# A change to a kernel

A Trainium2 kernel in raw Bass. Each change is traced through the code before it is run; then its result is given, and at the end why.

## The inputs

From the reference program:

~~~python
kernel_name = 'mk_lm_tower_d2_tok_ids512_r4_30dbb5'
~~~

The reference program's inputs, by name, type and shape:

~~~text
x: int32 [8, 500]
fside_BS_value: float32 [8, 500]
L0_tok_emb_table: float32 [15000, 128]
L0_tok_w_val: float32 [500, 128]
L0_tok_b_val: float32 [500, 128]
L0_tok_gamma_g: float32 [128]
L0_tok_beta_g: float32 [128]
L0_tok_gamma_v: float32 [128]
L0_tok_beta_v: float32 [128]
L0_attn_ln_gamma: float32 [128]
L0_attn_ln_beta: float32 [128]
L0_attn_Win: float32 [128, 128]
L0_attn_bin_: float32 [128]
L0_attn_Wout: float32 [128, 128]
L0_attn_bout: float32 [128]
L0_attn_Lambda_re: float32 [32, 64]
L0_attn_Lambda_im: float32 [32, 64]
L0_attn_Bmat: float32 [32, 64]
L0_attn_C_re: float32 [32, 64]
L0_attn_C_im: float32 [32, 64]
L0_attn_Dvec: float32 [32]
L0_ffn_Wr: float32 [128, 8]
L0_ffn_br: float32 [8]
L0_ffn_W1: float32 [8, 128, 512]
L0_ffn_b1: float32 [8, 512]
L0_ffn_W2: float32 [8, 512, 128]
L0_ffn_b2: float32 [8, 128]
L1_attn_Wq: float32 [128, 128]
L1_attn_bq: float32 [128]
L1_attn_Wk: float32 [128, 128]
L1_attn_bk: float32 [128]
L1_attn_Wv: float32 [128, 128]
L1_attn_bv: float32 [128]
L1_attn_Wo: float32 [128, 128]
L1_attn_bo: float32 [128]
L1_attn_samp_idx: int32 [2560]
L1_ffn_g1: float32 [128, 8]
L1_ffn_g2: float32 [8, 128, 8]
L1_ffn_W1: float32 [8, 8, 128, 256]
L1_ffn_b1: float32 [8, 8, 256]
L1_ffn_W2: float32 [8, 8, 256, 128]
L1_ffn_b2: float32 [8, 8, 128]
~~~

## The kernel

This version passes the check below. Parts that the changes do not touch are left out, as marked.

~~~python
from contextlib import ExitStack
import math
import concourse.bass as bass
from concourse import mybir
F32 = mybir.dt.float32
BF16 = mybir.dt.bfloat16
F16 = mybir.dt.float16
I32 = mybir.dt.int32
I16 = mybir.dt.int16
U32 = mybir.dt.uint32
U8 = mybir.dt.uint8
ALU = mybir.AluOpType
ACT = mybir.ActivationFunctionType
AX = mybir.AxisListType
D = 128
# ... lines 16 to 25 left out
MIDROW = 2048
MAGIC = 1.5 * 2.0 ** 23
H, DK, NSAMP = 8, 16, 2560
SPLIT = 5
class Ffn:
    def __init__(self, n, groups, experts, picks, hidden, wide, w1, b1, w2, b2):
        self.n, self.G, self.E, self.K = n, groups, groups * experts, picks
        self.HC = hidden // 128
        self.wide = wide
        self.names = w1, b1, w2, b2
        self.parts = [J * SPLIT, J * (B - SPLIT)] if n else [NT]
        self.part_blocks = [-(-t * R * picks // 128) for t in self.parts]
        self.blocks = sum(self.part_blocks)
        self.tiles = self.blocks + len(self.parts) * (self.E - 1)
        self.VE = len(self.parts) * self.E
        self.tab = self.tiles + 4 if n else self.tiles + 10
        self.turn_at = {self.turn_tile(n): n for n in range(2, self.blocks)}
        self.banks = self.E * NT // 512 or 1
        self.wcols = hidden + self.HC
        self.w1_at = 0 if n else W0_AT
        self.w2_at = self.w1_at + self.E * self.wcols
    def turn_tile(self, n):
        extra = n - self.part_blocks[0]
        return n - 2 if extra < 0 else self.part_blocks[0] - 2 - -4 * (extra + 1) // 3
    def blocks_for(self, tile):
        ends = 0
        for i, blocks in enumerate(self.part_blocks):
            ends += blocks
            if tile < ends + (i + 1) * (self.E - 1):
                return min(ends, tile - i * (self.E - 1) + 1)
U, RING = 4, 8
W0_AT = 24576
FFN = [Ffn(0, 1, 8, 2, 512, 8, "L0_ffn_W1", "L0_ffn_b1", "L0_ffn_W2", "L0_ffn_b2"),
       Ffn(1, 8, 8, 4, 256, 72, "L1_ffn_W1", "L1_ffn_b1", "L1_ffn_W2", "L1_ffn_b2")]
W2_EARLY = 16
A_AT = FFN[1].w2_at + W2_EARLY * 256
BIGC = FFN[1].w2_at + FFN[1].E * 256
TAB = FFN[1].tab
FIRST_TILES = FFN[1].part_blocks[0] + FFN[1].E - 1
COMBINE_AT, COMBINE_STEP = FIRST_TILES + 6, 4
FIRST_PICKS = 16 * SPLIT
BIAS_AT = 20
# ... lines 68 to 73 stand in the diff
    def __init__(self, eng, sem):
        self.eng, self.sem, self.n = eng, sem, 0
    def did(self, instruction):
        self.n += 1
        instruction.then_inc(self.sem, 1)
        return self.n
    def then(self, instruction):
        self.did(instruction)
        self.settle()
    def settle(self):
        self.eng.wait_ge(self.sem, self.n)
def bank_plan():
    plan = [("tokens", 0, "dve"), ("ssm", 0, "dve")]
    plan += [("lags", i, "dve") for i in range(4)] + [("zbias", 0, "dve")]
    for b in range(B + 1):
        plan += [("xT", b, "act")] * (b < B) + [("z", b - 1, "dve")] * (b > 0)
    for g in range(9):
        if g < 8:
            plan += [("conv", g, "act")]
        if g > 0:
            plan += [("convT", g - 1, "dve")]
    plan += [("yT", b, "act" if b % 2 else "dve") for b in range(B)]
    plan += [("out0", b, "act") for b in range(B)]
    for f in (0, 1):
        for b in range(B + 4) if f == 0 else ():
            plan += [("rT0", b, "act" if b % 2 else "dve")] * (b < B) + [("router0", b - 4, "dve")] * (b >= 4)
        plan += [(f"b1T{f}", 0, "dve")]
        plan += [(f"count{f}", 0, "dve")] + [(f"rank{f}", i, "dve") for i in range(FFN[f].banks)]
        plan += [(f"expert{f}", 0, "dve")]
        pairs = [p for b in range(B) for p in ((f"cT{f}", b, "act"), (f"bias{f}", b, "dve"))]
        for lo in (0, 7, 14) if f == 0 else ():
            some = pairs[lo:lo + 7]
            plan += [("skip", 0, "")] + some + [("skip", 0, "")] * (7 - len(some))
        plan += [(f"holder{f}", i, "dve") for i in range(len(FFN[f].parts))] + pairs * f
        if f == 0:
            plan += [("wT", 0, "dve"), ("cols", 0, "dve"), ("cnt", 0, "dve"), ("cntrow", 0, "dve")]
            plan += [("MT", 0, "dve"), ("outa", 0, "context")] + [(w, 0, "dve") for w in ("xsel", "qsel", "u")]
            plan += [("outa", 1, "context"), ("ss", 0, "act"), ("attT", 0, "dve"), ("xa", 0, "dve"), ("rT1", 0, "act")]
            plan += [("ctx", 0, "dve"), ("rT1", 1, "act"), ("outa", 2, "context")]
            for b in range(0, B, 2):
                plan += [("rT1", n, "act") for n in range(b, b + 2) if b] + [("router1", n, "dve") for n in range(b, b + 2)]
    return plan
def tower_kernel(nc, a, out):
# ... lines 117 to 128 left out
    with ExitStack() as ctx:
# ... lines 130 to 134 left out
        def sb(name, shape, dt=F32):
            return ctx.enter_context(nc.sbuf_tensor(name, shape, dt))
        xrows = nc.dram_tensor("xrows", (R * NT, D), F32)
        results = [nc.dram_tensor(f"results{n}", (tiles * 128, D), F32)
                   for n, tiles in enumerate((FFN[0].tiles, FIRST_TILES, FFN[1].tiles - FIRST_TILES))]
# ... lines 140 to 159 left out
        ids32 = early[0:NT, 0:R].bitcast(I32)
        ids32f = early[0:NT, 128:128 + R]
        val32 = early[0:NT, 256:256 + R]
        idsT = cst[:, 296:296 + NT].bitcast(I32)
# ... lines 164 to 181 left out
        itI = cst[:, 136:136 + KA + KB].bitcast(I32)
# ... lines 183 to 199 left out
        tileno_i = xbuf[:, 0:TAB].bitcast(I32)
        tokno = sb("tokno", [R, NT])
        holder = sb("holder", [128, HOLD], I32)
        ecolI = sb("ecolI", [128, 1], I32)
        ecol = sb("ecol", [128, 1])
        em8I = sb("em8I", [R, 8], I32)
# ... lines 206 to 209 left out
        table = sb("table", [1, 4 * TAB], U8)
        w0 = 2 * FFN[0].tab
        assert w0 % 16 == 0 and w0 + FFN[0].tab <= TAB
        tile_tables = [table[0:1, 0:w0], table[0:1, TAB:3 * TAB]]
        stage_tables = [table[0:1, w0:w0 + FFN[0].tab], table[0:1, 3 * TAB:4 * TAB]]
        place = [sb("place", [128, 4, NT], I32)] * 2
# ... lines 216 to 259 left out
        overs = [mask_views(0)["pick"][0:8, 0:FFN[0].tab // 2].bitcast(BF16), big[:, over_at:over_at + TAB // 2].bitcast(BF16)]
# ... lines 261 to 268 left out
        def slot_masks(f, g, part, engine):
            if f == 0:
                return {"dve": (0,), "pool": (1,), "act": (2, 3)}[engine]
# ... lines 272 to 274 left out
            return late[engine]
        def columns(c, part):
            if c.n == 0:
                return 0, HOLD
            first = sum(c.part_blocks[:part])
            return first, first + c.part_blocks[part]
# ... lines 281 to 289 left out
        wqT, wkT, wvT, woT = (take(128) for _ in range(4))
# ... lines 291 to 304 left out
        batch_row, chosen = take(1, 64), take(1, 64).bitcast(I32)
# ... lines 306 to 323 left out
        PHASES = ((0, 6), (6, B))
# ... lines 325 to 330 left out
        def early(what):
            return 5 * B + ("MT", "xsel", "qsel", "u", "ss", "attT", "xa", "ctx").index(what)
        SCALE = 1.0 / math.sqrt(DK)
        class Ring:
            def __init__(self, c):
                o = 128 * KEEP[1] if c.n else NT * D
                def take(n, w):
                    nonlocal o
                    r = [wide[:, o + w * i:o + w * i + w] for i in range(n)]
                    o += n * w
                    assert o <= 3 * NT * D
                    return r
                self.blocks = wide[:, 0:128 * KEEP[c.n]]
                self.w1 = take(U, c.wcols)
                o = max(o, 2 * NT * D)
                self.rows, self.hid = take(RING, 128), take(2, 128 * c.HC)
                self.res = take(RING, 128)
                self.res2 = [wide[:, o - 256 * n:o - 256 * n + 256].rearrange("p (o d) -> p o d", o=2) for n in range(RING // 2, 0, -1)]
        block = ctx.enter_context(nc.Block())
        def bank(n):
            return ps[:, n % 8, :]
        def wait_bank(eng, what, i=0):
            eng.wait_ge(S("bank_filled"), nfill[at[what, i]])
        def wait_evac(eng, what, i=0):
            n = at[what, i]
            eng.wait_ge(S("emptied_" + plan[n][2]), nth[n])
        def load_weights(eng, c):
            w1, b1, w2, _ = c.names
            g = "g e" if c.n else "e"
            src = a[w1].rearrange("g e d h -> (g e) d h") if c.n else a[w1]
            src2 = a[w2].rearrange("g e h d -> (g e) h d") if c.n else a[w2]
            w1v = big[:, c.w1_at:c.w1_at + c.E * c.wcols].rearrange("p (e w) -> p e w", e=c.E)
            w2v = big[:, c.w2_at:c.w2_at + c.E * c.HC * D].rearrange("p (e k d) -> p e k d", e=c.E, k=c.HC)
            hid = 128 * c.HC
            step = 8 if c.n else 4
            early = W2_EARLY if c.n else c.E
            for e in range(0, c.E, step):
                eng.dma_start(w1v[:, e:e + step, 0:hid], src[e:e + step].rearrange("e d h -> d e h")).then_inc(S(f"w{c.n}_ld"), 16)
                if e < early:
                    for i in range(e, e + step):
                        eng.dma_start(w2v[:, i], src2[i].rearrange("(k h) d -> h k d", k=c.HC)).then_inc(S(f"w{c.n}_ld"), 16)
# ... lines 372 to 388 stand in the diff
        def stored(c, tiles, u):
            return 16 * (len(range(u, tiles, RING)) + 1)
        def pick_of(n):
            b, i = n // 16, n % 16
            return i // J, J * b + i % J
        def store_rows(sp, c):
            sp.wait_ge(S(f"x{c.n + 1}_act"), B if c.n else B // 2)
            if c.n == 0:
                sp.wait_ge(S("x1_dve"), B // 2)
            for lo, hi in ((0, 112), (112, R)):
                sp.dma_start(xrows[:, :].rearrange("(p t) d -> p (t d)", p=R)[lo:hi], xbuf[lo:hi, :]).then_inc(S(f"x{c.n + 1}_st"), 16)
        def expert_dma(sp, c):
            p = f"f{c.n}_"
            if c.n:
                w2v = big[:, c.w2_at:c.w2_at + c.E * c.HC * D].rearrange("p (e k d) -> p e k d", e=c.E, k=c.HC)
                src2 = a[c.names[2]].rearrange("g e h d -> (g e) h d")
                sp.wait_ge(S("emptied_dve"), nth[at["outa", 1]])
                for i in range(W2_EARLY, c.E):
                    if i == (W0_AT - c.w2_at) // 256:
                        sp.wait_ge(S("f1_placed"), 1)
                    sp.dma_start(w2v[:, i], src2[i].rearrange("(k h) d -> h k d", k=c.HC)).then_inc(S("w1_late"), 16)
            ring = Ring(c)
            def pair(n):
                part = results[0] if c.n == 0 else results[1 if n < FIRST_TILES // 2 else 2]
                n -= FIRST_TILES // 2 if part is results[2] else 0
                return part[256 * n:256 * n + 256, :].rearrange("(o p) d -> p o d", p=128)
            def tiles(first_tile, count):
                for u in range(1, count, 2):
                    sp.wait_ge(S(p + "res_ready"), first_tile + (u + 3))
                    sp.dma_start(pair(first_tile // 2 + u // 2),
                                 ring.res2[u // 2]).then_inc(S(p + f"res_st{u - 1}"), 16)
            for i in range(c.tiles // RING):
                tiles(i * RING, RING)
            rest = c.tiles % RING
            tiles(c.tiles - rest, rest)
            for u in range(0, RING, 2):
                sp.wait_ge(S(p + f"res_st{u}"), 16 * (c.tiles // RING + (u < rest) + 1))
            sp.wait_ge(S(p + "w1_ready"), c.tiles + 5)
            sp.wait_ge(S(p + "hid_dve"), c.tiles + 3)
            sp.wait_ge(S(p + "hid_act"), c.tiles + 3)
            sp.sem_inc(S(p + "results_in"), 1)
        def expert_vector(dve, c, combine_pick):
            p, ring, v = f"f{c.n}_", Ring(c), nc.vector
            w1v = big[:, c.w1_at:c.w1_at + c.E * c.wcols]
            half = c.HC // 2
            hid = 128 * c.HC
            def stage(w1, u):
                v.tensor_copy(ring.w1[u % U], w1v[:, bass.ds(w1, c.wcols)]).then_inc(S(p + "w1_ready"), 1)
            def turn(n):
                kept = 128 * (n % KEEP[c.n])
                v.tensor_copy(ring.blocks[:, kept:kept + 128], ps[:, n % 2, 0:128]).then_inc(S(p + "blocks_in"), 1)
            def rectify(u):
                w = ring.w1[u % U]
                for k in range(half, c.HC):
                    last = v.tensor_scalar(ring.hid[u % 2][:, 128 * k:128 * k + 128], ps[:, 4 + u % 2, 128 * k:128 * k + 128],
                                           w[:, hid + k:hid + k + 1], 0.0, ALU.add, ALU.max)
                last.then_inc(S(p + "hid_dve"), 1)
# ... lines 446 to 465 stand in the diff
                        dve.wait_ge(S(p + "turned"), n + 1)
# ... lines 467 to 473 stand in the diff
            for i in range(0, c.tiles, RING):
                tiles(i, min(RING, c.tiles - i))
            words.free()
        def expert_scalar(act, c):
            p, ring, s = f"f{c.n}_", Ring(c), nc.scalar
            half, hid = c.HC // 2, 128 * c.HC
            def rectify(u):
                w = ring.w1[u % U]
                for k in range(half):
                    last = s.activation(ring.hid[u % 2][:, 128 * k:128 * k + 128], ps[:, 2 + u % 2, 128 * k:128 * k + 128],
                                        ACT.Relu, bias=w[:, hid + k:hid + k + 1])
                last.then_inc(S(p + "hid_act"), 1)
            act.sem_inc(S(p + "hid_act"), 2)
            act.sem_inc(S(p + "res_ready"), 2)
            for u in range(0, RING, 2):
                act.sem_inc(S(p + f"res_st{u}"), 16)
            act.wait_ge(S(p + "hid_filled"), 3)
            act.wait_ge(S(p + "w1_ready"), 3)
            rectify(0)
            def tiles(first_tile, count):
                for u in range(count):
                    act.wait_ge(S(p + "hid_filled"), first_tile + (u + 4))
                    rectify(u + 1)
                    act.wait_ge(S(p + "res_filled"), first_tile + (u + 3))
                    if u % 2 == 0:
                        act.wait_ge(S(p + f"res_st{u}"), first_tile * (16 // RING) + 16)
                    s.copy(ring.res[u], ps[:, 6 + u % 2, 0:D]).then_inc(S(p + "res_ready"), 1)
            for i in range(c.tiles // RING):
                tiles(i * RING, RING)
            tiles(c.tiles // RING * RING, c.tiles % RING)
        def expert_tensor(pe, c):
            p, ring, t = f"f{c.n}_", Ring(c), nc.tensor
            w2v = big[:, c.w2_at:c.w2_at + c.E * c.HC * D]
            def turn(u):
                t.transpose(ps[:, u % 2, 0:128], ring.rows[u % RING], ident).then_inc(S(p + "turned"), 1)
            def first(u, kept):
                turned = ring.blocks[:, bass.ds(kept, 128)]
                for k in range(c.HC):
                    last = t.matmul(ps[:, (2 if k < c.HC // 2 else 4) + u % 2, 128 * k:128 * k + 128], ring.w1[u % U][:, 128 * k:128 * k + 128],
                                    turned, start=True, stop=True)
                last.then_inc(S(p + "hid_filled"), 1)
            def second(w2, u):
                w = w2v[:, bass.ds(w2, c.HC * D)]
                for k in range(c.HC):
# ... lines 518 to 524 stand in the diff
            turn(0)
            pe.wait_ge(S("row_ld1"), 16 + earlier_rows(c, 1))
            turn(1)
            pe.wait_ge(S(p + "w1_ready"), 3)
            pe.wait_ge(S(p + "blocks_in"), 1)
            first(0, 0)
# ... lines 531 to 537 stand in the diff
                        pe.wait_ge(S(f"row_ld{n % RING}"), 16 * (n // RING) + 16 + earlier_rows(c, n))
                        pe.wait_ge(S(p + "blocks_in"), n - 1)
                        turn(n)
# ... lines 541 to 550 stand in the diff
        def attention_dma(sp):
            sp.wait_ge(S("emptied_dve"), nth[at["cntrow", 0]])
            every = stack[6 * DK:SROWS].rearrange("p w o h t -> p w (o h t)")
            sp.dma_start(every[:, 0, :].rearrange("p (n t) -> p n t", t=R),
                         onesb[0:1, 0:R].unsqueeze(1).broadcast_to([1, 2 * H * J, R])).then_inc(S("mask_in"), 16)
            sp.dma_start(every[:, 1, :].rearrange("p (n t) -> p n t", t=L),
                         maskrow.unsqueeze(1).broadcast_to([1, 2 * H, L])).then_inc(S("mask_in"), 16)
            def store_part(b, n, ready):
                sp.wait_ge(S(ready), b + 1)
                sp.dma_start(ap(parts_d, (b * 6 + n) * D * L, [[L, D], [3 * D * L, 2], [1, L]]),
                             parts[:, :, n, :]).then_inc(S(f"part{n + 1}_st"), 16)
            def load_part(b, n):
                sp.wait_ge(S(f"part{n + 1}_st"), 16 * (b + 1))
                for w, order in enumerate((q_parts, k_parts)):
                    for g in range(6):
                        if order[g] == n:
                            sp.dma_start(stack[DK * g:DK * g + DK, w, b % 2].rearrange("p h t -> p (h t)"),
                                         ap(parts_d, (b * 6 + w * 3 + n) * D * L, [[H * L, DK], [1, H * L]])
                                         ).then_inc(S(f"stack{b % 2}"), 16)
            for b in range(B):
                sp.wait_ge(S("xa_ready"), b + 1)
                sp.dma_start(ap(xattn, b * L * D, [[D, R], [R * D, J], [1, D]]), x[:, J * b:J * b + J, :]).then_inc(S("xa_st"), 16)
                store_part(b, 0, "part1_ready")
                store_part(b, 1, "part2_ready")
                if b >= 2:
                    sp.wait_ge(S("scores_filled"), len(GROUPS) * (b - 1))
                load_part(b, 0)
                store_part(b, 2, "parts_ready")
                load_part(b, 1)
                load_part(b, 2)
        @block.sync
        def _(sp):
            def load(dst, src, sem):
                sp.dma_start(dst, src).then_inc(S(sem), 16)
            load(ids32[:, :], a["x"].rearrange("b (j p) -> (b j) p", p=R), "ld_ids")
            load(val32[:, :], a["fside_BS_value"].rearrange("b (j p) -> (b j) p", p=R), "ld_ids")
            load(wv, a["L0_tok_w_val"].rearrange("(j p) d -> p j d", p=R), "ld_wv")
            load(bv, a["L0_tok_b_val"].rearrange("(j p) d -> p j d", p=R), "ld_wv")
            for q, n in enumerate(["Lambda_re", "Lambda_im", "C_re", "C_im", "Bmat"]):
                for r in range(2):
                    load(ssm5[:, q, r, :], a["L0_attn_" + n], "ld_ssm")
            sp.wait_ge(S("dskip_zero"), 1)
            load(dskip[KA - 1:KA, :], a["L0_attn_Dvec"].rearrange("(o n) -> o n", o=1), "ld_ssm")
            for q, n in enumerate(["gamma_g", "beta_g", "gamma_v", "beta_v"]):
                load(rows[:, q, :], a["L0_tok_" + n].partition_broadcast(R), "ld_val")
            load(wsm[:, 0, :], a["L0_attn_Win"], "ld_w")
            load(wsm[:, 1, :], a["L0_attn_Wout"], "ld_w")
            load(lnc[:, 0:1], a["L0_attn_ln_gamma"].rearrange("(d o) -> d o", o=1), "ld_w")
            load(lnc[:, 1:2], a["L0_attn_ln_beta"].rearrange("(d o) -> d o", o=1), "ld_w")
            load(rowv[:, 0, :], a["L0_attn_bin_"].rearrange("(o d) -> o d", o=1), "ld_w")
            load(bias3[:, 0:D], a["L0_attn_bout"].partition_broadcast(3), "ld_bias")
            load(bias3[:, D:2 * D], a["L1_attn_bo"].partition_broadcast(3), "ld_bias")
            load(bias3[:, 2 * D:], a["L0_ffn_br"].partition_broadcast(3), "ld_bias")
            load(wr[:, 0, 0:8], a["L0_ffn_Wr"], "ld_router")
            load(wr[:, 1, 0:8], a["L1_ffn_g1"], "ld_router")
            load(wr[:, 1, 8:72].rearrange("p (g e) -> p g e", g=8), a["L1_ffn_g2"].rearrange("g d e -> d g e"), "ld_router")
            load(b1r[0:32, 0, :], a["L0_ffn_b1"].rearrange("e (k h) -> (e k) h", k=4), "ld_router")
            load(b1r[:, 1, :], a["L1_ffn_b1"].rearrange("g e (k h) -> (g e k) h", k=2), "ld_router")
            load(b2[0:8, 0, :], a["L0_ffn_b2"], "ld_router")
            load(b2[:, 1, :], a["L1_ffn_b2"].rearrange("g e d -> (g e) d"), "ld_router")
# ... lines 611 to 621 left out
            for w, n in enumerate("qkvo"):
                load(wraw[:, w, :], a["L1_attn_W" + n].rearrange("(h d) i -> d h i", h=H) if w < 2 else a["L1_attn_W" + n], "ld_attn")
                load(arow[:, w, :], a["L1_attn_b" + n].rearrange("(o d) -> o d", o=1), "ld_attn")
            load(sidx.bitcast(I32), a["L1_attn_samp_idx"].rearrange("(p s) -> p s", p=128), "ld_attn")
# ... lines 626 to 636 left out
        @block.gpsimd
        def _(pool):
# ... lines 639 to 649 left out
            for col, top, bot in ((0, math.pi / 2, 0.0), (1, 0.0, -math.pi / 2), (2, math.pi / 2, math.pi)):
                me.then(gp.memset(alpha[0:64, col:col + 1], top))
# ... lines 652 to 658 left out
            me.did(gp.iota(tokno[:, :].bitcast(I32), pattern=[[1, NT]], base=-MIDROW, channel_multiplier=NT))
# ... lines 660 to 682 left out
            me.did(gp.iota(i500.bitcast(I32), pattern=[[1, L]], base=0, channel_multiplier=0))
            me.did(gp.iota(batch_row.bitcast(I32), pattern=[[0, 1]], base=0, channel_multiplier=1))
# ... lines 685 to 689 left out
            for f in (0, 1):
                c = FFN[f]
                q = f"f{f}_"
# ... lines 693 to 710 left out
                for j in range(c.blocks):
                    if j == c.part_blocks[0]:
                        wait_evac(pool, f"holder{f}", 1)
                    if j >= RING:
                        pool.wait_ge(S(q + "turned"), j - RING + 1)
                    gp.indirect_dma_start(ring.rows[j % RING], None, xrows[:, :],
                                          bass.IndirectOffsetOnAxis(ap=holder[:, j:j + 1], axis=0)
                                          ).then_inc(S(f"row_ld{j % RING}"), 16)
# ... lines 719 to 725 left out
                if f:
                    pool.wait_ge(S(q + "turned"), c.blocks)
                    for u in range(0, RING, 2):
# ... lines 729 to 786 left out
        @block.vector
        def _(dve):
# ... lines 789 to 821 left out
            def route(c, me, dve):
                f, m = c.n, mask_views(c.n)
                TT, TS = v.tensor_tensor, v.tensor_scalar
                q = f"f{f}_"
# ... lines 826 to 834 left out
                def top(src, hot, n, best, index):
# ... lines 836 to 851 left out
                if f == 0:
                    me.did(v.tensor_copy(m["rest"][:, 0:256], m["lg"]))
                    top(lg, oh[0], 1, small(0, 1), small(2, 1))
                    without(lg, oh[0], flat)
                    top(lg, oh[1], 1, small(1, 1), small(2, 1))
# ... lines 857 to 870 left out
                else:
                    le = m["le"].rearrange("p (g e t) -> p g e t", g=8, e=8)
                    tmp = m["tmp"].rearrange("p (g e t) -> p g e t", g=8, e=8)
                    top(lg, oh[0], 1, small(0, 1), small(12, 1))
                    without(lg, oh[0], flat)
                    top(lg, oh[1], 1, small(1, 1), small(13, 1))
# ... lines 877 to 882 left out
                    top(rest, eh[0], 2, small(4, 2), small(14, 2))
                    without(rest, eh[0], flat)
                    top(rest, eh[1], 2, small(6, 2), small(16, 2))
# ... lines 886 to 929 left out
                wait_bank(dve, f"count{f}")
                pc = bank(at[f"count{f}", 0])
                last_block = ncol[0:c.VE, :]
                me.did(TS(last_block, pc[0:c.VE, 128:129], 127.0, 1.0 / 128.0, ALU.add, ALU.mult))
                if f:
                    me.did(v.tensor_copy(begin[:, 1:c.E], pc[0:R, 0:c.E - 1]))
                    emptied(TS(begin[:, c.E + 1:c.VE], pc[0:R, c.E:c.VE - 1], 128.0 * c.part_blocks[0], None, ALU.add))
                else:
                    emptied(v.scalar_tensor_tensor(begin[:, 1:c.E], tileno[0:R, 1:c.E], float(SPAN), pc[0:R, 0:c.E - 1], ALU.mult, ALU.add))
                me.settle()
                me.then(TS(last_block, last_block, 127.0 / 256.0, MAGIC, ALU.subtract, ALU.add))
                me.then(TS(last_block, last_block, MAGIC, 1.0, ALU.subtract, ALU.max))
                TS(overs[f], tileno[0:c.VE, 0:c.tab], ecol[0:c.VE, :], last_block, ALU.subtract, ALU.is_ge).then_inc(S(q + "counted"), 1)
                dve.wait_ge(S("emptied_dve"), nth[at[f"count{f}", 0]])
                ne = c.E // c.banks
                for i in range(c.banks):
                    wait_bank(dve, f"rank{f}", i)
                    w = slice(ne * NT * i, ne * NT * (i + 1))
                    slots = m["slot"].bitcast(I16)[:, 0:c.E * NT] if f else m["slot"]
                    lo = 0
                    for n, part in enumerate(c.parts):
                        at_ = c.E * n + ne * i
                        last = TT(out=slots[:, w].rearrange("p (e t) -> p e t", t=NT)[:, :, lo:lo + part],
                                  in0=bank(at[f"rank{f}", i])[0:R, 0:ne * NT].rearrange("p (e t) -> p e t", t=NT)[:, :, lo:lo + part],
                                  in1=begin[:, at_:at_ + ne].unsqueeze(2).broadcast_to([R, ne, part]), op=ALU.add)
                        lo += part
                        if lo < NT:
                            me.did(last)
                    emptied(last)
                wait_bank(dve, f"expert{f}")
                tab = c.tab
                one, block, wrap, second = (m["tmp"][0:1, tab * n:tab * n + tab] if f else
                                            (m["tmp"][0:1, 0:tab] if n == 0 else m["rest"][0:1, tab * n - tab:tab * n]) for n in range(4))
                emptied(TS(one, bank(at[f"expert{f}", 0])[0:1, 0:tab], float(c.VE - 1), None, ALU.min))
                dve.wait_ge(S("emptied_dve"), nth[at[f"expert{f}", 0]])
                keep = float(KEEP[f])
                numbers = tileno[0:1, 0:tab]
                tiles_ = tile_tables[f].rearrange("o (t w) -> o t w", w=2)
                me.did(TT(out=block, in0=numbers, in1=one, op=ALU.subtract))
                if f:
                    me.then(TS(second, one, float(c.E), None, ALU.is_ge))
# ... lines 971 to 980 stand in the diff
                        me.then(TT(out=m["tmp"], in0=flat(oh[k]), in1=S_, op=ALU.mult))
                        me.then(v.tensor_reduce(out=sm[:, k, :], in_=m["tmp"].rearrange("p (e t) -> p t e", t=NT), axis=AX.X, op=ALU.add))
                else:
                    s4 = S_.bitcast(I16)[:, 0:2048].rearrange("p (g e t) -> p g e t", g=8, e=8)
                    w16, rest16 = m["tmp"].bitcast(I16)[:, 0:2048], m["rest"].bitcast(I16)[:, 0:512]
                    for i in range(2):
                        hot_g = hotb[:, 256 * i:256 * i + 256].rearrange("p (g t) -> p g t", g=8).unsqueeze(2).broadcast_to([R, 8, 8, NT])
                        me.then(TT(out=w16.rearrange("p (g e t) -> p g e t", g=8, e=8), in0=s4, in1=hot_g, op=ALU.mult))
                        me.then(TT(out=w16[:, 0:1024], in0=w16[:, 0:1024], in1=w16[:, 1024:2048], op=ALU.add))
                        me.then(TT(out=w16[:, 0:512], in0=w16[:, 0:512], in1=w16[:, 512:1024], op=ALU.add))
                        me.then(TT(out=rest16[:, 256 * i:256 * i + 256], in0=w16[:, 0:256], in1=w16[:, 256:512], op=ALU.add))
                    rest = rest16.rearrange("p (i e t) -> p i e t", i=2, e=8)
                    for j in range(2):
                        me.then(TT(out=v4("pick", 2), in0=eh[j], in1=rest, op=ALU.mult))
                        for i in range(2):
                            me.then(v.tensor_reduce(out=sm[:, 2 * i + j, :], in_=v4("pick", 2)[:, i].rearrange("p e t -> p t e"),
                                                    axis=AX.X, op=ALU.add))
                of, within = sm[:, 4:4 + c.K, :], sm[:, 8:8 + c.K, :]
                if f:
                    experts = of.rearrange("p (i j) t -> p j i t", i=2)
                    groups_first = sm[:, 8:10, :]
                    lo = J * SPLIT
                    me.did(TS(groups_first[:, :, 0:lo], sm[:, 12:14, 0:lo], 8.0, 72.0, ALU.mult, ALU.add))
                    me.then(TS(groups_first[:, :, lo:], sm[:, 12:14, lo:], 8.0, 72.0 + c.E - 1 - FIRST_TILES, ALU.mult, ALU.add))
                    for j in range(2):
                        me.did(TT(out=experts[:, j], in0=groups_first, in1=sm[:, 14 + 2 * j:16 + 2 * j, :], op=ALU.add))
                    me.settle()
                else:
                    me.then(TS(of, sm[:, 0:c.K, :], (SPAN - 1) / 2.0, 1.0 / SPAN, ALU.subtract, ALU.mult))
                    me.then(TS(of, of, MAGIC, None, ALU.add))
                    me.then(TS(of, of, MAGIC, None, ALU.subtract))
                    me.then(v.scalar_tensor_tensor(sm[:, 0:c.K, :], of, -float(SPAN), sm[:, 0:c.K, :], ALU.mult, ALU.add))
                me.then(v.scalar_tensor_tensor(place[f][0:R, 0:c.K, :], of, 128.0, sm[:, 0:c.K, :], ALU.mult, ALU.add))
                me.then(TS(of, sm[:, 0:c.K, :], 63.5, 1.0 / 128.0, ALU.subtract, ALU.mult))
                me.then(TS(of, of, MAGIC, None, ALU.add))
                me.then(TS(of, of, MAGIC, None, ALU.subtract))
                v.scalar_tensor_tensor(within, of, -128.0, sm[:, 0:c.K, :], ALU.mult, ALU.add).then_inc(S(q + "placed"), 1)
                hot_slot, hot_tile, _ = hot_views(f)
                dve.wait_ge(S(q + "placed"), 1)
                def take_holder(part):
                    lo, hi = columns(c, part)
# ... lines 1022 to 1071 left out
            def attention_weights(me, dve):
                dve.wait_ge(S("ld_attn"), 16 * 9)
                dve.wait_ge(S("aconst_ready"), 1)
                me.did(v.tensor_copy(i500, i500.bitcast(I32)))
                me.did(v.tensor_copy(qk_bias.rearrange("p w (d h) -> p w d h", h=H), arow[:, 0:2, :].rearrange("p w (h d) -> p w d h", h=H)))
                me.did(v.tensor_reduce(out=own8, in_=ident.rearrange("p (d h) -> p h d", h=H), axis=AX.X, op=ALU.add))
                me.then(v.tensor_copy(batch_row, batch_row.bitcast(I32)))
# ... lines 1079 to 1081 left out
                me.then(v.tensor_copy(sidf, sidx.bitcast(I32)))
# ... lines 1083 to 1193 left out
            def take_u(dve, ph):
                lo, n = phase(ph)
                first = uz.offset + (72 if ph == 0 else 64) * PHASES[ph][0]
                take_piece(dve, "u", ph, lambda p: v.tensor_copy(
                    bass.AP(tensor=uz.tensor, offset=first, ap=[list(uz.ap[0]), [72, n // H], [1, H]]),
# ... lines 1199 to 1269 left out
            def add_context(b):
# ... lines 1271 to 1273 left out
                row = bank(at["outa", i])[0:R, D * k:D * k + D].unsqueeze(1).broadcast_to([R, J, D])
                me.did(TT(out=hv, in0=row, in1=hv, op=ALU.add))
# ... lines 1276 to 1287 left out
            me.then(v.tensor_copy(tokno[:, :], tokno[:, :].bitcast(I32)))
# ... lines 1289 to 1448 left out
            for f in (0, 1):
                c = FFN[f]
                q = f"f{f}_"
# ... lines 1452 to 1473 left out
                w1v = big[:, c.w1_at:c.w1_at + c.E * c.wcols].rearrange("p (e w) -> p e w", e=c.E)
                emptied(v.tensor_copy(w1v[:, :, 128 * c.HC:], bank(at[f"b1T{f}", 0])[:, 0:c.E * c.HC].rearrange("p (e k) -> p e k", e=c.E)))
# ... lines 1476 to 1483 left out
                else:
                    inside = len([n for n in range(c.tiles - COMBINE_AT) if n % COMBINE_STEP])
# ... lines 1486 to 1496 left out
        @block.scalar
        def _(act):
# ... lines 1499 to 1508 left out
            def normalize(n, b, src, dst, done):
                act.wait_ge(S("scales_ready"), n + 1)
                for t in range(J * b, J * b + J):
                    last = s.activation(dst[:, t, :], src[:, t, :], ACT.Identity, bias=shift[:, t:t + 1], scale=rs[:, t:t + 1])
# ... lines 1513 to 1526 left out
            for b in range(B):
                for t in range(J * b, J * b + J):
                    last = s.activation(vw[:, t, :], bvg[:, t % J, :], ACT.Identity, scale=val_root[:, t:t + 1])
# ... lines 1530 to 1552 left out
            for f in (0, 1):
# ... lines 1554 to 1574 left out
                hot_slot, _, far = hot_views(f)
                for g, (part, k, b) in enumerate(hot_groups(c)):
# ... lines 1577 to 1579 left out
                    for j in masks:
                        t = J * b + j
                        me.did(s.activation(far[:, g % 2, j - J // 2], tileno[0:R, 0:128], ACT.Abs, bias=sm[:, 8 + k, t:t + 1], scale=-1.0))
                    me.settle()
                    s.activation(hot_slot[:, g % 2, masks[0]:], far[:, g % 2, masks[0] - J // 2:], ACT.Relu, bias=ones[0:R, 0:1],
                                 scale=-1.0).then_inc(S(f"f{f}_hot_slot_act"), 1)
# ... lines 1586 to 1591 left out
                if f == 0:
# ... lines 1593 to 1595 left out
                    for b in range(B):
# ... lines 1597 to 1601 left out
                        s.activation(xbar[:, b:b + 1], p[:, 0:1], ACT.Identity, scale=1.0 / NSAMP).then_inc(S("front_read"), 1)
                        p = front_bank(b, 2)
                        me.then(s.activation(kcol[:, b:b + 1], p[:, 0:1], ACT.Identity, bias=bcol[:, 1:2]))
                        s.activation(kcol[:, b:b + 1], kcol[:, b:b + 1], ACT.Identity, bias=bcol[:, 1:2], scale=-1.0
                                     ).then_inc(S("front_read"), 1)
                        act.wait_ge(S("front_read"), 5 * b + 3)
                        if 2 <= b < B - 1:
                            for i in range(J * FFN[0].K):
# ... lines 1610 to 1612 left out
                                s.activation(got[n % 8][0:R, :], got[n % 8][0:R, :], ACT.Identity,
                                             scale=gate[0][:, k, tile:tile + 1]).then_inc(S("weighted"), 1)
# ... lines 1615 to 1627 left out
                    for stage in range(2):
                        n = phase(stage)[1]
                        act.wait_ge(S("nmx_ready"), stage + 1)
                        p = early_bank("ss") if stage == 0 else bank(at["ss", 0])
                        last = s.activation(att[0:n, :], p[0:n, 0:L], ACT.Exp, bias=nmx[0:n, :], scale=SCALE, accum_out=asum[0:n, :])
                        if stage == 0:
# ... lines 1634 to 1644 left out
        @block.tensor
        def _(pe):
# ... lines 1647 to 1684 left out
            def attention_products():
# ... lines 1686 to 1742 left out
                turn("rT1", "x2_act", 1, 0)
                wait_evac(pe, "xa")
                filled(products_ctx(use("ctx"), 1))
                turn("rT1", "x2_act", 2, 1)
# ... lines 1747 to 1844 left out
            def turn(what, ready, n, b):
# ... lines 1846 to 1850 left out
            for b in range(B + 1):
                if b < B:
                    turn("xT", "x0_ready", b + 1, b)
# ... lines 1854 to 1882 left out
            def bias_row(p, at_, times, wide):
                t.matmul(p[0:R, 0:times * wide], onesb[0:3, 0:R], bias3b[:, at_:at_ + wide].unsqueeze(1).broadcast_to([3, times, wide]),
# ... lines 1885 to 1893 left out
            for f in (0, 1):
                c = FFN[f]
                q = f"f{f}_"
# ... lines 1897 to 1910 left out
                if f == 0:
                    for b in range(B + 4):
                        if b < B:
                            turn("rT0", "x1_dve" if b % 2 else "x1_act", b // 2 + 1, b)
                        if b >= 4:
                            scored(b - 4)
                else:
                    for b in range(0, B, 2):
                        for n in (b, b + 1) if b else ():
                            turn("rT1", "x2_act", n + 1, n)
# ... lines 1921 to 1923 left out
                filled(t.transpose(p[:, 0:c.E * c.HC], b1r[0:c.E * c.HC, f, :], ident[0:c.E * c.HC, 0:c.E * c.HC]))
                pe.wait_ge(S(q + "counted"), 1)
                p = use(f"count{f}")
# ... lines 1927 to 1936 left out
                filled(t.matmul(p[0:1, 0:c.tab], onesb[0:c.VE, 0:1], overs[f], start=True, stop=True))
                hot_slot, hot_tile, _ = hot_views(f)
# ... lines 1939 to 1954 left out
                for g, (part, k, group_batch) in enumerate(hot_groups(c)):
# ... lines 1956 to 1958 left out
                    first = g == (c.K * SPLIT if part else 0)
                    last_one = g == (groups if part or f == 0 else c.K * SPLIT) - 1
                    if f and first:
# ... lines 1962 to 1967 left out
                    for j in range(J):
                        last = t.matmul(kept[:, 0:hi - lo], hot_slot[:, g % 2, j], hot_tile[:, g % 2, j, 0:hi - lo],
                                        start=first and j == 0, stop=last_one and j == J - 1)
# ... lines 1971 to 1987 left out
                pe.wait_ge(S(q + "res_ready"), c.tiles + 2)
                pe.wait_ge(S(q + "hid_dve"), c.tiles + 3)
                pe.wait_ge(S(q + "hid_act"), c.tiles + 3)
# ... lines 1991 to 1997 left out
_OUTS = [((8, 500, 128), 'float32')]
def kernel(**inputs):
# ... lines 2000 to 2005 left out
    for name in inputs:
        arr = _np.ascontiguousarray(inputs[name])
        arrays[f"in_{name}_dram"] = arr
        args[name] = nc.dram_tensor(f"in_{name}_dram", arr.shape, _mybir.dt.from_np(arr.dtype), kind="ExternalInput").ap()
    shape, dtype = _OUTS[0]
    out = nc.dram_tensor("out_0_dram", shape, _mybir.dt.from_np(_np.dtype(dtype)), kind="ExternalOutput").ap()
# ... lines 2012 to 2014 left out
~~~

## The check

Each version is built for the chip and then run in the instruction-level simulator with its race detector on. The run must end, and the outputs must be finite and agree with the reference within bounds. A version can fail by a data race, a semaphore race, a deadlock, NaN or inf, wrong values, a read of memory that it has not written, or a refusal by the build. The simulator fills memory that was never written with NaN and refuses most reads of bytes that still belong to an earlier tile.

## Change 1, to the kernel above

~~~diff
--- before.py
+++ after.py
@@ -68,6 +68,8 @@
 HOLD = 128
 SPAN = 16384
 KEEP = {0: 32, 1: 67}
+PE_WORDS_AT = 3
+DVE_WORDS_AT = 2
 def ap(t, offset, dims):
     return bass.AP(tensor=t, offset=offset, ap=[list(d) for d in dims])
 class Steps:
@@ -372,17 +374,21 @@
         def weight_loads(c):
             return c.E // (8 if c.n else 4) + (W2_EARLY if c.n else 8)
         class Words:
-            def __init__(self, engine, p, count, tops):
-                self.engine, self.tops = engine, tops
-                self.regs = [engine.alloc_register(f"{p}word{n}") for n in range(count)]
-            def load(self, row, at_, count):
-                self.engine.reg_load(self.regs[0:count], row[0:1, at_:at_ + count])
-            def value(self, n, which, scale):
-                word = self.engine.snap(self.regs[n], min_val=0, max_val=max(self.tops))
-                word = nc.s_assert_within(word, 0, self.tops[which], skip_runtime_bounds_check_because="the tables hold clipped numbers")
-                return word * scale
+            def __init__(self, engine, p, table, tiles):
+                self.engine, self.table, self.tiles = engine, table.bitcast(I32), tiles
+                self.count = table.shape[-1] * RING // (4 * tiles)
+                self.sets = [[engine.alloc_register(f"{p}word{k}_{n}") for n in range(self.count)] for k in range(2)]
+            def load(self, turn):
+                at_ = turn * self.count
+                self.engine.reg_load(self.sets[turn % 2], self.table[0:1, at_:at_ + self.count])
+            def value(self, tile, byte, scale, top):
+                per = 4 * self.count // RING
+                word, bit = divmod(8 * (tile % RING * per + byte), 32)
+                reg = self.engine.snap(self.sets[tile // RING % 2][word])
+                field = (reg >> bit if bit else reg) & 255
+                return nc.s_assert_within(field * scale, 0, top * scale, skip_runtime_bounds_check_because="the tables hold clipped numbers")
             def free(self):
-                for r in self.regs:
+                for r in self.sets[0] + self.sets[1]:
                     self.engine.free_register(r)
         def earlier_rows(c, u):
             return 16 * len(range(u % RING, FFN[0].blocks, RING)) if c.n else 0
@@ -446,20 +452,19 @@
             dve.sem_inc(S(p + "w1_ready"), 2)
             dve.sem_inc(S(p + "hid_dve"), 2)
             dve.wait_ge(S(f"w{c.n}_ld"), 16 * weight_loads(c))
-            words = Words(dve, p, RING, (c.E - 1, KEEP[c.n] - 1))
-            words.load(tile_tables[c.n], 0, RING)
+            words = Words(dve, p, stage_tables[c.n], c.tab)
+            words.load(0)
             dve.wait_ge(S("bank_filled"), nfill[at[f"holder{c.n}", len(c.parts) - 1]])
             stage(0, 0)
             dve.wait_ge(S(p + "turned"), 1)
             v.tensor_copy(ring.blocks[:, 0:128], ps[:, 0, 0:128]).then_inc(S(p + "blocks_in"), 1)
-            stage(words.value(2, 0, c.wcols), 1)
+            stage(words.value(1, 0, c.wcols, c.E - 1), 1)
             dve.wait_ge(S(p + "turned"), 2)
             v.tensor_copy(ring.blocks[:, 128:256], ps[:, 1, 0:128]).then_inc(S(p + "blocks_in"), 1)
-            stage(words.value(4, 0, c.wcols), 2)
+            stage(words.value(2, 0, c.wcols, c.E - 1), 2)
             dve.wait_ge(S(p + "hid_filled"), 3)
             rectify(0)
             def tiles(first_tile, count):
-                words.load(stage_tables[c.n], first_tile, count)
                 for u in range(count):
                     if first_tile + u in c.turn_at:
                         n = c.turn_at[first_tile + u]
@@ -467,7 +472,12 @@
                         turn(n)
                     dve.wait_ge(S(p + "hid_filled"), first_tile + (u + 4))
                     rectify(u + 1)
-                    stage(words.value(u, 0, c.wcols), u + 3)
+                    if u == DVE_WORDS_AT and first_tile + RING < c.tiles:
+                        words.load(first_tile // RING + 1)
+                    if first_tile + u + 3 < c.tiles:
+                        stage(words.value(first_tile + u + 3, 0, c.wcols, c.E - 1), u + 3)
+                    else:
+                        stage(0, u + 3)
                     n = first_tile + u - COMBINE_AT
                     if c.n and n >= 0 and n % COMBINE_STEP:
                         combine_pick(n - n // COMBINE_STEP - 1)
@@ -518,7 +528,8 @@
                     last = t.matmul(ps[:, 6 + u % 2, 0:D], ring.hid[u % 2][:, 128 * k:128 * k + 128],
                                     w[:, D * k:D * k + D], start=k == 0, stop=k == c.HC - 1)
                 last.then_inc(S(p + "res_filled"), 1)
-            words = Words(pe, p, 2 * RING, (c.E - 1, KEEP[c.n] - 1))
+            words = Words(pe, p, tile_tables[c.n], c.tab)
+            words.load(0)
             pe.sem_inc(S(p + "hid_filled"), 2)
             pe.sem_inc(S(p + "res_filled"), 2)
             pe.wait_ge(S("row_ld0"), 16 + earlier_rows(c, 0))
@@ -531,7 +542,6 @@
             if c.n:
                 pe.wait_ge(S("w1_late"), 16 * (c.E - W2_EARLY))
             def tiles(first_tile, count):
-                words.load(tile_tables[c.n], 2 * first_tile, 2 * count)
                 for u in range(count):
                     if first_tile + u in c.turn_at:
                         n = c.turn_at[first_tile + u]
@@ -541,10 +551,12 @@
                     if first_tile + u + 1 < c.tiles:
                         pe.wait_ge(S(p + "blocks_in"), c.blocks_for(first_tile + u + 1))
                     pe.wait_ge(S(p + "w1_ready"), first_tile + (u + 4))
-                    first(u + 1, words.value(2 * u + 1, 1, 128))
+                    first(u + 1, words.value(first_tile + u + 1, 1, 128, KEEP[c.n] - 1))
                     pe.wait_ge(S(p + "hid_dve"), first_tile + (u + 3))
                     pe.wait_ge(S(p + "hid_act"), first_tile + (u + 3))
-                    second(words.value(2 * u, 0, c.HC * D), u)
+                    second(words.value(first_tile + u, 0, c.HC * D, c.E - 1), u)
+                    if u == PE_WORDS_AT and first_tile + RING < c.tiles:
+                        words.load(first_tile // RING + 1)
             for i in range(0, c.tiles, RING):
                 tiles(i, min(RING, c.tiles - i))
             words.free()
@@ -971,10 +983,10 @@
                     me.did(TT(out=block, in0=block, in1=second, op=ALU.add))
                     me.then(v.scalar_tensor_tensor(one, second, -float(c.E), one, ALU.mult, ALU.add))
                 me.did(v.tensor_copy(tiles_[:, :, 0], one))
-                me.did(v.tensor_copy(stage_tables[f][:, 0:tab - 3], one[:, 3:tab]))
+                me.did(v.tensor_copy(stage_tables[f], one))
                 me.settle()
                 me.then(TS(wrap, block, keep, -keep, ALU.is_ge, ALU.mult))
-                me.then(TT(out=tiles_[:, 0:tab - 1, 1], in0=block[:, 1:tab], in1=wrap[:, 1:tab], op=ALU.add))
+                me.then(TT(out=tiles_[:, :, 1], in0=block, in1=wrap, op=ALU.add))
                 S_ = m["slot"]
                 if f == 0:
                     for k in range(2):
~~~

### Trace

1. Hunks, in order.
- Two constants appear: `PE_WORDS_AT = 3`, `DVE_WORDS_AT = 2`.
- `Words` now holds an I32 view of a byte table and two register sets. It extracts bytes by shift and mask.
- `expert_vector` uses `stage_tables[c.n]`, with `words.load(0)` ahead of the loop and later loads at u == 2. The last `stage` calls take 0.
- `expert_tensor` gets `words.load(0)` before its first wait, with later loads at u == 3. The indices become absolute tile numbers.
- `route` writes `stage_tables[f]` unshifted, and byte 1 of `tiles_` unshifted.
- No semaphore increment or wait is added or removed. PSUM banks are untouched.

2. Sizes. J = 4, NT = 32 and R = 125 follow from the 500-row output and `FIRST_PICKS`.
- FFN 0: one part of 32, ceil(8000/128) = 63 blocks, 70 tiles, tab 80.
- FFN 1: parts 20 and 12, 79 + 47 = 126 blocks, tiles 126 + 2·63 = 252, tab 256. So TAB = 256 and `table` has 1024 bytes.
- Views: `w0` = 160. `tile_tables` are bytes 0–159 and 256–767; `stage_tables` are 160–239 and 768–1023. They are disjoint.
- All starts are multiples of 4, so the I32 views keep the word alignment that the Trainium skill's SBUF page asks for, relative to the table's base. The base address is the allocator's and is not printed.

3. Does `count` divide evenly? Vector: 80·8/(4·80) = 2 and 256·8/(4·256) = 2. Tensor: 160·8/320 = 4 and 512·8/1024 = 4. `per` is 1 and 2. Eight tiles therefore take 2 or 4 words exactly.

4. Do the loads stay in range?
- FFN 0 has turns 0 to 8. Vector turn 8 reads words 16–17 of 20; tensor turn 8 reads 32–35 of 40.
- FFN 1 has turns 0 to 31. Vector turn 31 reads 62–63 of 64; tensor reads 124–127 of 128.

Every load is inside its view.

5. Are all those bytes written? `v.tensor_copy(stage_tables[f], one)` writes 80 or 256 bytes, with `one` also tab wide. `tiles_[:, :, 0]` and `tiles_[:, :, 1]` cover both bytes of all tab pairs. Formerly byte 1 of the last pair and the last three stage bytes were unwritten; the word loads would need some of these, and the route hunk fills them. No NaN or unwritten read arises.

6. Are the shifted meanings preserved?
- Stage: the old entry n was `one[n + 3]`, read at n = tile. Now entry n is `one[n]`, read at tile + 3.
- Block: the old byte 1 of pair n was `block[n + 1]`, read as `2 * u + 1`. Now pair n has `block[n]`, read at `first_tile + u + 1`.
- Prologue: the old registers 2 and 4 were the experts of tiles 1 and 2. The new calls are `value(1, ...)` and `value(2, ...)`.

All three agree.

7. Byte extraction by hand.
- Tensor, tile 5, byte 1: 8·(5·2 + 1) = 88, giving word 2, bit 24. That is byte 11 of the turn, which is pair 5, byte 1, in little-endian order.
- Vector, tile 13: 13 % 8 = 5, offset 40, giving word 1, bit 8, which is byte 5 of turn 1.

Could a sign in bit 31 spoil it? The mask `& 255` follows the shift, so even an arithmetic shift yields the byte.

8. Register set schedule, tensor engine.
- Turn 0, u = 0..6 uses tiles 0 to 7 from set 0. At u = 3 turn 1 is loaded into set 1. At u = 7 `first` takes tile 8 from set 1 and `second` takes tile 7 from set 0.
- Turn 1, u = 3 loads turn 2 into set 0, whose last use was tile 7 in the previous turn.
- Middle, first_tile 120: at u = 3 turn 16 goes to set 0. Turn 14 used that set last at u = 7 of first_tile 112.
- Last, FFN 1, first_tile 248: at u = 3 `first` takes tile 252, where 252 // 8 = 31, the set already loaded. No load follows, since 256 < 252 is false.
- Last, FFN 0: u = 5 takes tile 70, and 70 // 8 = 8, also loaded.

9. Vector engine. At u = 2 `rectify` comes first, then the load, then `stage` of tile first_tile + 5 from the current set. At u = 5 tile first_tile + 8 needs the next set, which is loaded. The set being overwritten last served u = 4 of the previous turn. In FFN 1, first_tile 248, u = 0 stages tile 251; u = 1, 2, 3 stage 0. In FFN 0, u = 3..5 of the last turn stage 0. The `w1_ready` increments still come once per tile, so the final tiles + 5 awaited is unchanged. Is a zero-staged slot used for real? `first(u + 1)` for tile 252 or 70 uses staged weights, and that tile's result is never passed to `second`, since u stops at tiles − 1. Its ring slot is written with valid expert 0 weights.

10. Snap freshness: each `value` calls `self.engine.snap(...)` after the relevant load, in the engine's own program order, so no value outlives a rewrite of its register. Registers fall from 8 to 4 and from 16 to 8, plus expression temporaries.

11. Ranges. The second FFN's expert is `one` less 64 when `second` is 1, so 0..63. Blocks reach 126 at tile 252: 252 − 127 + 1, wrapped to 59. FFN 0's tile 70 gives 63 − 32 = 31. These lie within `top * scale`. Later padding entries may exceed the top, but no `value` call names them. Entry 0's byte 1 is never read.

12. The riskiest move: the tensor engine's `words.load(0)` now precedes `pe.wait_ge(S("row_ld0"), ...)` and the `w1_ready` wait. Can it read the table before the Vector engine writes it? The last table write is `me.then(TT(out=tiles_[:, :, 1], ...))`, which settles on its semaphore. After it the same queue issues the instruction that increments `placed`. The hot masks depend on `sm[:, 8 + k, ...]`, which that `placed` instruction writes. The tensor engine multiplies `hot_slot` by `hot_tile` before `expert_tensor`. The waits at lines 1939–1967 are left out, but those matmuls consume data made after `placed`. So the table is complete before `load(0)`. The vector load keeps its old place after the settled writes.

13. Write-after-read: does FFN 1's route overwrite words of FFN 0 still being loaded? Bytes 0–239 against 256–1023 do not meet. Inside the route hunk, `one` and `block` are settled by `me.settle()` before `wrap`, and `wrap` by `me.then` before the last add. That add reads `block` and `wrap` at full width; FFN 0 places them at `rest` columns 0–79 and 80–159, disjoint.

14. Legality: `reg_load` takes 2 or 4 I32 words where it took 8 or 16 bytes. Whether the builder's expressions accept `>>` and `&` on a snapped value without bounds is not printed, and the Trainium skill does not say. The bounds assertion is given afterwards on the product, so the dynamic slices have known limits, as before: max (E − 1)·wcols, (E − 1)·HC·D, or (KEEP − 1)·128.

15. Weighing. Indexing, sets, coverage and counts all close. The riskiest new access is the early tensor-engine table load. It is closed by the settled `tiles_` write ahead of `placed`, on which the holder matmuls' inputs depend. What remains is small doubt over unprinted waits and the expression builder. The forecast is that the version passes.

Verdict before the run: it passes the check (chance of passing: 87 in 100).

### Result

The version passed the check. It also gave the right result on a Trainium2 chip.

## Why change 1 passed

A near version read memory that it had not written, or went out of bounds:

~~~text
RuntimeError: Attempt to read data for sbuf tensor table (id: 31) accessed memory that's partially uninitialized
~~~

From that version to this one:

~~~diff
--- before.py
+++ after.py
@@ -552,5 +552,5 @@
                         pe.wait_ge(S(p + "blocks_in"), c.blocks_for(first_tile + u + 1))
                     pe.wait_ge(S(p + "w1_ready"), first_tile + (u + 4))
-                    first(u + 1, words.value(first_tile + u, 1, 128, KEEP[c.n] - 1))
+                    first(u + 1, words.value(first_tile + u + 1, 1, 128, KEEP[c.n] - 1))
                     pe.wait_ge(S(p + "hid_dve"), first_tile + (u + 3))
                     pe.wait_ge(S(p + "hid_act"), first_tile + (u + 3))
@@ -987,5 +987,5 @@
                 me.settle()
                 me.then(TS(wrap, block, keep, -keep, ALU.is_ge, ALU.mult))
-                me.then(TT(out=tiles_[:, 0:tab - 1, 1], in0=block[:, 1:tab], in1=wrap[:, 1:tab], op=ALU.add))
+                me.then(TT(out=tiles_[:, :, 1], in0=block, in1=wrap, op=ALU.add))
                 S_ = m["slot"]
                 if f == 0:
~~~

The easiest place to break was the last pair of the second FFN's `tile_tables`. There `c.tab` is 256, so the view has 512 bytes, and `c.tiles` is 252. The tensor engine's `words.load(31)` takes words 124 to 127, bytes 496 to 511, although `value` extracts no block byte past tile 252. A word load needs every byte written, padding included. The message shows the simulator enforcing this.

`me.then(TT(out=tiles_[:, :, 1], in0=block, in1=wrap, op=ALU.add))` fills byte 1 of all 256 pairs, and `me.did(v.tensor_copy(tiles_[:, :, 0], one))` fills byte 0.

The near version wrote only `tiles_[:, 0:tab - 1, 1]`, leaving byte 511 empty. Its run stopped on `table` as "partially uninitialized". The message names no instruction; that load is the likely one. In the first FFN the missing byte would be 159, while its last load ends at byte 143. The near version's `words.value(first_tile + u, 1, ...)` matched its shifted table, as the new index matches the unshifted one, so the index was not the cause.

The earlier kernel wrote the same shortened range but loaded only `2 * count` bytes, ending at byte 503.

The trace in hindsight. Step 5 decided it: the word loads need the padding bytes and the route hunk fills them. Recounted, the bytes at stake are 253 to 255 of the second FFN's stage view (its last load covers 248 to 255) and byte 511 of its pair view.

Step 11 is false in "Entry 0's byte 1 is never read": `words.load(0)` reads bytes 0 to 15, so that byte is read. Only `value` never extracts it, and the full add writes it.

Step 12 rested partly on left-out tensor waits. The pass with the race detector on supports the early load. Step 14's doubt over `>>` and `&` is settled by the build, and the chip run gave the right result too.

To carry over. When byte loads of a table become word loads of a fixed group, compare the last byte of the last load with the last byte written, padding included, even where no later expression extracts it.
